# A change to a kernel

A Trainium2 kernel in raw Bass. Each change is traced through the code before it is run; then its result is given, and at the end why.

## The inputs

From the reference program:

~~~python
kernel_name = 'mk_metaformer_d1_conv_nchw2048_r4_f9501d'
_drawn_inputs = setup_inputs
def setup_inputs(seed: int=0):
    np.random.seed(seed)
    _w = jnp.asarray
    def _rec_inputs():
        import jax
        import jax.numpy as jnp
        _gk = jax.random.key(seed)
        x = -0.0003929 + 0.9999 * jax.random.normal(jax.random.fold_in(_gk, 1), (4, 512, 16, 32), jnp.float32)
        return x
    x = _rec_inputs()
    def _L0_conv_setup():
        import jax, jax.numpy as jnp
        import numpy as np
        B, L, H, D = (4, 512, 16, 32)
        KERNEL_SIZES = (3, 7, 15)
        C = H * D
        def _causal_dwconv(x_flat, w):
            k = w.shape[-1]
            return jax.lax.conv_general_dilated(x_flat, w, window_strides=(1,), padding=[(k - 1, 0)], dimension_numbers=('NCH', 'OIH', 'NCH'), feature_group_count=x_flat.shape[1])
        key = jax.random.key(seed)
        k0, k1, k2, k3, k4 = jax.random.split(key, 5)
        x = jax.random.normal(k0, (B, L, H, D), dtype=jnp.float32)
        w3 = jax.random.normal(k1, (C, 1, 3), dtype=jnp.float32) * 0.02
        w7 = jax.random.normal(k2, (C, 1, 7), dtype=jnp.float32) * 0.02
        w15 = jax.random.normal(k3, (C, 1, 15), dtype=jnp.float32) * 0.02
        bound = 1.0 / np.sqrt(3 * D)
        w_mix = jax.random.uniform(k4, (D, 3 * D), dtype=jnp.float32, minval=-bound, maxval=bound)
        return {'x': x, 'w3': w3, 'w7': w7, 'w15': w15, 'w_mix': w_mix}
    _L0_conv_all = _L0_conv_setup()
    _L0_conv_in = {k: v for k, v in _L0_conv_all.items() if k in ('w3', 'w7', 'w15', 'w_mix')}
    del _L0_conv_all
    def _L0_ffn_setup():
        import jax, jax.numpy as jnp
        import numpy as np
        NUM_EXPERTS = 8
        TOP_K = 2
        FFN_DIM = 512
        HIDDEN_DIM = 1024
        key = jax.random.key(seed)
        k0, k1, k2, k3, k4 = jax.random.split(key, 5)
        scale = 0.02
        return {'hidden_states': jax.random.normal(k0, (2, 256, FFN_DIM), dtype=jnp.float32), 'gate_w': jax.random.normal(k1, (NUM_EXPERTS, FFN_DIM), dtype=jnp.float32) * scale, 'w1': jax.random.normal(k2, (NUM_EXPERTS, FFN_DIM, HIDDEN_DIM), dtype=jnp.float32) * scale, 'w2': jax.random.normal(k3, (NUM_EXPERTS, HIDDEN_DIM, FFN_DIM), dtype=jnp.float32) * scale, 'w3': jax.random.normal(k4, (NUM_EXPERTS, FFN_DIM, HIDDEN_DIM), dtype=jnp.float32) * scale}
    _L0_ffn_all = _L0_ffn_setup()
    _L0_ffn_in = {k: v for k, v in _L0_ffn_all.items() if k in ('gate_w', 'w1', 'w2', 'w3')}
    del _L0_ffn_all
    return {'x': x, 'L0_conv_w3': _L0_conv_in['w3'], 'L0_conv_w7': _L0_conv_in['w7'], 'L0_conv_w15': _L0_conv_in['w15'], 'L0_conv_w_mix': _L0_conv_in['w_mix'], 'L0_ffn_gate_w': _L0_ffn_in['gate_w'], 'L0_ffn_w1': _L0_ffn_in['w1'], 'L0_ffn_w2': _L0_ffn_in['w2'], 'L0_ffn_w3': _L0_ffn_in['w3']}
def setup_inputs(seed=0):
    import zlib
    import numpy as np
    out = dict(_drawn_inputs(seed))
    spreads = {}
    factors = {'L0_conv_w3': 4.47, 'L0_conv_w7': 3.127}
    for name, (base, spread) in spreads.items():
        noise = np.random.default_rng([zlib.crc32(name.encode()), seed]).standard_normal(out[name].shape)
        drawn = base * np.exp(spread * noise) if base else spread * noise
        out[name] = jnp.asarray(drawn.astype(out[name].dtype))
    for name, factor in factors.items():
        out[name] = (out[name] * factor).astype(out[name].dtype)
    return out
~~~

## The kernel

This version passes the check below. Parts that the changes do not touch are left out, as marked.

~~~python
from contextlib import ExitStack
import concourse.bass as bass
from concourse import mybir
F32 = mybir.dt.float32
F32R = mybir.dt.float32r
I32 = mybir.dt.int32
ALU = mybir.AluOpType
ACT = mybir.ActivationFunctionType
AX_X = mybir.AxisListType.X
P = 128
NB = 4
L = 512
C = 512
NQ = L // P
D = 32
NBLK = C // D
TAPS = (3, 7, 15)
NS = len(TAPS)
LAGS = tuple(NQ * -(-(k + NQ - 1) // NQ) for k in TAPS)
PAD = max(LAGS) // NQ - 1
CHUNKS = NS * max(LAGS) // NQ
WB = 3
XB = 4
NG = C // P
NT = NB * NG
E = 8
# ... lines 27 to 33 stand in the diff
EPS_T = 1e-5
def metaformer(nc, x, w3c, w7c, w15c, w_mix, gate_w, w1, w2, w3, out):
    taps_dram = (w3c, w7c, w15c)
    x_nat = x.rearrange("b (i q) h w -> b i q (h w)", q=NQ)
    out_nat = out.rearrange("b (i q) h w -> b i q (h w)", q=NQ)
# ... lines 39 to 45 left out
    with ExitStack() as ctx:
        def sb(name, shape, dt=F32, c=ctx):
            return c.enter_context(nc.sbuf_tensor(name, shape, dt))
        def sem(name):
            return ctx.enter_context(nc.semaphore(name))
        xn_dram = nc.dram_tensor("xn_rows", [TOKENS, L], F32, kind="Internal").ap()
        acc_dram = nc.dram_tensor("acc_rows", [TOKENS + P, L], F32, kind="Internal").ap()
        ident = sb("ident", [P, P])
        below = sb("below", [P, P])
        ones = sb("ones", [P, P])
# ... lines 56 to 64 stand in the diff
        gather_at = sb("gather_at", [P, 1], I32)
        add_at = sb("add_at", [P, 1], I32)
        tile_units = sb("tile_units", [1, TILES], I32)
        tile_last = sb("tile_last", [1, TILES], I32)
# ... lines 69 to 83 stand in the diff
            xnT = sb("xnT", [P, NQ, P], c=s)
            xs = sb("xs", [P, NBLK, NB, PAD + P], c=s)
            xs_hi = sb("xs_hi", [P, NBLK, NB, PAD + P], F32R, c=s)
            wc = sb("wc", [P, WB, CHUNKS * P], c=s)
            wc_hi = sb("wc_hi", [P, WB, CHUNKS * P], F32R, c=s)
            taps = [sb(f"taps{n}", [P, NBLK, v], c=s) for n, v in enumerate(LAGS)]
            mixT = sb("mixT", [P, NS, D], c=s)
            xin = sb("xin", [P, 2, NB, NQ, P], c=s)
# ... lines 92 to 102 left out
        with ExitStack() as s:
            w_lo = sb("w_lo", [P, UNITS, 4, 512], F32R, c=s)
            w_hi = sb("w_hi", [P, UNITS, 4, 512], F32R, c=s)
            w_raw = sb("w_raw", [P, UNITS, 4, 512], c=s)
        with ExitStack() as s:
            rows = sb("rows", [P, 2, NG, L], c=s)
            ot = sb("ot", [P, 2, NQ, C], c=s)
        sb("held2", [P, 3 * UNITS * 4 * 512])
# ... lines 111 to 124 stand in the diff
        mom = sb("mom", [P, 2, 6, NBLK])
        st6 = sb("st6", [P, 6])
        mv = sb("mv", [P, 2])
        rstd_t = sb("rstd_t", [P, 1])
        B = [ctx.enter_context(nc.psum_tensor(f"bank{n}", [P, 512], F32)) for n in range(8)]
        x_in = [sem(f"x_in{c}") for c in range(NG)]
        x_blocks = sem("x_blocks")
        taps_in, small_in = sem("taps_in"), sem("small_in")
        copies_ready, taps_ps, taps_out = sem("copies_ready"), sem("taps_ps"), sem("taps_out")
        taps_zeroed, consts = sem("taps_zeroed"), sem("consts")
        pool_step, dve_step = sem("pool_step"), sem("dve_step")
        mix4_ready, small_ps, small_out = sem("mix4_ready"), sem("small_ps"), sem("small_out")
        xt_ps0, xs_out, pads = sem("xt_ps0"), sem("xs_out"), sem("pads")
        mom_ready, mom_ps = sem("mom_ready"), sem("mom_ps")
        var_in, sd_out = sem("var_in"), sem("sd_out")
        xs_norm, xs_hi_out, xs_lo_out = sem("xs_norm"), sem("xs_hi_out"), sem("xs_lo_out")
        last_lo_out = sem("last_lo_out")
        wc_ready, wc_hi_out, wc_lo_out = sem("wc_ready"), sem("wc_hi_out"), sem("wc_lo_out")
        conv_ps, conv_out = sem("conv_ps"), sem("conv_out")
        ct_ps, resid = sem("ct_ps"), sem("resid")
        tok_ps, tok_out, xn_ready = sem("tok_ps"), sem("tok_out"), sem("xn_ready")
        xn_st = [sem(f"xn_st{n}") for n in range(XB)]
        acc_st = [sem(f"acc_st{b}") for b in range(NB)]
        spare_st = sem("spare_st")
# ... lines 149 to 156 stand in the diff
        unit_done = sem("unit_done")
        silu_out, h_out, hT_ps, hT_hi_out, hT_lo_out = (sem("silu_out"), sem("h_out"), sem("hT_ps"),
                                                        sem("hT_hi_out"), sem("hT_lo_out"))
        y_out, y_st = sem("y_out"), sem("y_st")
        all_added = sem("all_added")
        rows_in = [sem("rows_in0"), sem("rows_in1")]
        rows_ps, ot_out = sem("rows_ps"), sem("ot_out")
        out_st = [sem("out_st0"), sem("out_st1")]
        CONSTS = 8
        STEPS = NBLK + 7
        def gb(n):
            return n // NB, n % NB
        def tokens(n):
            g, b = gb(n)
            return X[:, b, 4 * g:4 * g + 4, :, :].rearrange("p k q d -> p (k q d)")
        def col(n):
            g, b = gb(n)
            return NG * b + g
        def high_half(eng, e, k):
            eng.wait_ge(raw_in[k], (e + 1) * 16)
            eng.activation(w_hi[:, k, :, :], w_raw[:, UNITS - 1 - k, :, :], ACT.Copy).then_inc(hi_ready, 1)
        def low_half(eng, e, k):
            eng.wait_ge(hi_ready, e * UNITS + (k + 1))
            eng.tensor_tensor(w_lo[:, k, :, :], w_raw[:, UNITS - 1 - k, :, :], w_hi[:, k, :, :],
                              ALU.subtract).then_inc(lo_ready, 1)
        def taps_view(n):
            at = NBLK * sum(TAPS[:n])
# ... lines 184 to 233 left out
        def _(pool):
            steps = [0]
            def then_next(ins):
                steps[0] += 1
                ins.then_inc(pool_step, 1)
                pool.wait_ge(pool_step, steps[0])
# ... lines 240 to 243 left out
            pool.affine_select(out=ident[:], in_=ident[:], compare_op=ALU.not_equal, fill=1.0, base=0,
                               pattern=[[-1, P]], channel_multiplier=1).then_inc(consts, 1)
            then_next(pool.memset(same[:], 0.0))
            for a in range(NQ):
                v = same[:].rearrange("p (q m) -> p q m", q=NQ)
                then_next(pool.affine_select(out=v, in_=v, compare_op=ALU.not_equal, fill=1.0 / NQ,
                                             base=-D * a, pattern=[[0, NQ], [-1, D]], channel_multiplier=1))
            pool.memset(ones[:], 1.0).then_inc(consts, 1)
# ... lines 252 to 257 stand in the diff
                parts, at = head_parts(i), 0
                for n in sorted({p[0] for p in parts}):
                    run = [p for p in parts if p[0] == n]
                    nb, v, blk, j = len(run), LAGS[n], run[0][1], run[0][2]
                    ins = pool.tensor_tensor(
                        wc[:, i % WB, at:at + nb * v * D].rearrange("p (b v d) -> p b v d", b=nb, v=v),
                        taps[n][:, blk:blk + nb, ::-1].unsqueeze(3).broadcast_to([P, nb, v, D]),
                        mixT[:, j:j + nb, :].unsqueeze(2).broadcast_to([P, nb, v, D]), ALU.mult)
                    at += nb * v * D
                ins.then_inc(wc_ready, 1)
            pool.wait_ge(taps_out, NS * NQ)
# ... lines 269 to 276 left out
            wc_low(pool, WB)
            x_low(pool, 2)
            multiply_taps(WB + 1)
# ... lines 280 to 306 stand in the diff
                pool.wait_ge(y_out, t1)
                pool.indirect_dma_start(
                    out=acc_dram, out_offset=bass.IndirectOffsetOnAxis(ap=add_at[:, 0:1], axis=0),
                    in_=y[:], in_offset=None, compute_op=ALU.add).then_inc(y_st, 16)
                pool.wait_ge(y_st, added)
            for n in range(XB):
# ... lines 313 to 321 stand in the diff
                with pool.If_ne(live.val, 0):
                    pool_tile(t, pool.snap(t + 1), pool.snap(t * 16 + 16))
                    pool.nop()
            pool.sem_inc(all_added, 1)
        @block.scalar
        def _(act):
# ... lines 328 to 373 left out
            for i in range(2, STEPS):
# ... lines 375 to 377 left out
                if 0 <= n < NT:
# ... lines 379 to 384 left out
                    act.wait_ge(var_in, NG + n + 1)
                    act.activation(rstd_t[:], rstd_t[:], ACT.Sqrt).then_inc(sd_out, 1)
                n = i - 6
                if 0 <= n < NT:
                    act.wait_ge(xn_ready, n + 1)
                    act.dma_start(xn_dram[P * col(n):P * col(n) + P, :],
                                  xnb[:, n % XB, :, :].rearrange("p q i -> p (q i)")).then_inc(xn_st[n % XB], 16)
                    act.wait_ge(xnT_ps, n + 1)
                    if n >= 1:
                        act.wait_ge(logit_ps, n)
                    act.activation(xnT[:].rearrange("p q i -> p (q i)"), B[6][:], ACT.Copy).then_inc(xnT_out, 1)
                if 5 <= i + WB < NBLK:
                    wc_high(i + WB)
# ... lines 398 to 404 stand in the diff
            act.activation(xT_hi[:], B[6][:].rearrange("p (q i) -> p q i", i=P), ACT.Copy).then_inc(xT_hi_out, 1)
            def act_tile(t, e):
                last = act.value_load(tile_last[0:1, bass.ds(t, 1)], min_val=0, max_val=1)
                def next_expert(*ks):
                    with act.If_ne(last.val, 0):
                        for k in ks:
                            act.wait_ge(unit_done, t * UNITS + (k + 1))
                            high_half(act, e + 1, k)
                def silu(j):
                    act.wait_ge(unit_done, t * UNITS + (2 * j + 1))
# ... lines 415 to 425 left out
                act.activation(xT_hi[:], B[6][:].rearrange("p (q i) -> p q i", i=P),
                               ACT.Copy).then_inc(xT_hi_out, 1)
                next_expert(3)
# ... lines 429 to 438 stand in the diff
                with act.If_ne(live.val, 0):
                    act_tile(t, live // UNITS)
                    act.nop()
            for m in range(NT):
                b, g = m // NG, m % NG
# ... lines 444 to 449 left out
        def _(pe):
# ... lines 451 to 454 left out
            for q in range(NQ):
                ins = pe.transpose(B[5][:, P + E * q:P + E * q + E], gatew[:, q::NQ], ident[0:E, 0:E])
# ... lines 457 to 459 left out
            for n in range(NS):
                ins = pe.matmul(taps_view(n), copies[:].rearrange("d q m -> d (q m)"),
# ... lines 462 to 469 left out
            def turn_x(c):
                for b in range(NB):
# ... lines 472 to 474 left out
                    for k in range(4):
                        ins = pe.transpose(B[2 + b][:, P * k:P * k + P],
                                           X[:, b, 4 * c + k, :, :].rearrange("p q d -> p (q d)"), ident[:])
                    ins.then_inc(xt_ps0, 1)
            def conv(i):
# ... lines 480 to 488 left out
                for a, (blk, d) in enumerate(parts):
                    cols, at = slice(P * a, P * a + P), slice(PAD - d, PAD - d + P)
                    pe.matmul(out, wc_hi[:, i % WB, cols], xs_hi[:, blk, :, at], start=(a == 0), stop=False)
                    pe.matmul(out, wc_hi[:, i % WB, cols], xs_lo[:, blk, :, at], start=False, stop=False)
                    ins = pe.matmul(out, wc_lo[:, i % WB, cols], xs_hi[:, blk, :, at],
                                    start=False, stop=(a == len(parts) - 1))
                ins.then_inc(conv_ps, 1)
# ... lines 496 to 499 left out
            moments(1)
            turn_x(3)
            moments(2)
# ... lines 503 to 508 stand in the diff
                n = i - 4
                if 0 <= n < NT:
                    g, b = gb(n)
                    pe.wait_ge(conv_out, 4 * g + 4)
                    if n >= 2:
                        pe.wait_ge(resid, n - 1)
                    for k in range(4):
                        ins = pe.transpose(B[2 + n % 2][:, P * k:P * k + P], cs[:, (4 * g + k) % 8, b, :], ident[:])
                    ins.then_inc(ct_ps, 1)
                n = i - 5
                if 0 <= n < NT:
# ... lines 520 to 523 left out
                    for q in range(NQ):
                        ins = pe.transpose(B[4 + n % 2][:, P * q:P * q + P], xc[:, n % 2, q, :], ident[:])
                    ins.then_inc(tok_ps, 1)
                n = i - 6
                if 0 <= n < NT:
# ... lines 529 to 531 left out
                    for q in range(NQ):
                        ins = pe.transpose(B[6][:, P * q:P * q + P], xnb[:, n % XB, q, :], ident[:])
                    ins.then_inc(xnT_ps, 1)
                n = i - 7
# ... lines 536 to 554 stand in the diff
                    ins = pe.transpose(B[6][:, P * q:P * q + P], xg[:, q, :], ident[:])
                ins.then_inc(xg_ps, 1)
            def product(bank, stat_hi, stat_lo, k, c, start, stop):
# ... lines 558 to 561 left out
            def pe_tile(t, units):
                def up(k):
                    pe.wait_ge(lo_ready, units + k)
                    for c in range(4):
                        ins = product(k, xT_hi[:, c, :], xT_lo[:, c, :], k, c, c == 0, c == 3)
                    ins.then_inc(unit_done, 1)
                def turn_h(j):
                    pe.wait_ge(h_out, t * 2 + (j + 1))
                    for c in range(4):
                        ins = pe.transpose(B[4 + j][:, P * c:P * c + P], h[:, j, P * c:P * c + P], ident[:])
                    ins.then_inc(hT_ps, 1)
                def down(j, chunks):
                    for c in chunks:
                        ins = product(7, hT_hi[:, j, c, :], hT_lo[:, j, c, :], 4 + j, c,
                                      j == 0 and c == 0, j == 1 and c == 3)
# ... lines 577 to 582 stand in the diff
                up(3)
                turn_tokens(t + 2)
                pe.wait_ge(lo_ready, units + 4)
                pe.wait_ge(hT_lo_out, t * 2 + 1)
                if not isinstance(t, int):
# ... lines 588 to 590 left out
                down(0, (2, 3)).then_inc(unit_done, 1)
                pe.wait_ge(lo_ready, units + 5)
                pe.wait_ge(hT_lo_out, t * 2 + 2)
# ... lines 594 to 599 stand in the diff
                    pe_tile(t, units)
            for m in range(NT):
                b, g = m // NG, m % NG
# ... lines 603 to 605 left out
                for q in range(NQ):
                    ins = pe.transpose(B[m % 4][:, P * q:P * q + P], rows[:, b % 2, g, P * q:P * q + P], ident[:])
                ins.then_inc(rows_ps, 1)
        @block.vector
        def _(dve):
            steps = [0]
            def then_next(ins):
                steps[0] += 1
                ins.then_inc(dve_step, 1)
                dve.wait_ge(dve_step, steps[0])
# ... lines 616 to 625 left out
            for n, k in enumerate(TAPS):
                for p in range(NQ):
                    at, rows_p = LAGS[n] - k - p, slice(D * p, D * p + D)
# ... lines 629 to 638 left out
            def row_moments(c):
                for b in range(NB):
                    dve.wait_ge(xs_out, NB * c + b + 1)
                    for k in range(4):
                        ins = dve.bn_stats(bn6[:, NB * k + b, :], xs[:, 4 * c + k, b, PAD:])
# ... lines 644 to 663 left out
            def normalise(c):
# ... lines 665 to 667 left out
                for k in range(4):
                    for b in range(NB):
                        m, v = NB * k + b, xs[:, 4 * c + k, b, PAD:]
                        ins = dve.tensor_scalar(v, v, mean_all[:, m:m + 1], dev[:, m:m + 1], ALU.subtract, ALU.mult)
                ins.then_inc(xs_norm, 1)
# ... lines 673 to 675 left out
            for c in range(NG):
                second_moment(c)
                if c + 2 < NG:
                    to_blocks(c + 2)
                variance(c)
                if c + 1 < NG:
# ... lines 682 to 687 stand in the diff
                    g, b = gb(n)
                    dve.wait_ge(ct_ps, n + 1)
                    if n >= 2:
                        dve.wait_ge(tok_ps, n - 1)
                    dve.tensor_tensor(xc[:, n % 2, :, :].rearrange("p q (k d) -> p k q d", d=D),
                                      B[2 + n % 2][:].rearrange("p (k q d) -> p k q d", q=NQ, d=D),
                                      X[:, b, 4 * g:4 * g + 4, :, :], ALU.add).then_inc(resid, 1)
                n = i - 5
                if 0 <= n < NT:
# ... lines 697 to 699 left out
                    dve.tensor_scalar(rstd_t[:], mv[:, 1:2], EPS_T, None, ALU.add).then_inc(var_in, 1)
                    dve.wait_ge(sd_out, NG + n + 1)
                    then_next(dve.reciprocal(rstd_t[:], rstd_t[:]))
                    if n >= XB:
                        dve.wait_ge(xn_st[n % XB], 16 * (n // XB))
                        dve.wait_ge(xnT_ps, n + 1 - XB)
                    dve.tensor_scalar(xnb[:, n % XB, :, :].rearrange("p q i -> p (q i)"), tokens(n), mv[:, 0:1], rstd_t[:],
# ... lines 707 to 815 stand in the diff
                                  ALU.subtract).then_inc(xT_lo_out, 1)
            def dve_tile(t, e):
                last = dve.value_load(tile_last[0:1, bass.ds(t, 1)], min_val=0, max_val=1)
# ... lines 819 to 822 left out
                def gate_up(j):
                    dve.wait_ge(silu_out, t * 2 + (j + 1))
                    dve.wait_ge(unit_done, t * UNITS + (2 * j + 2))
                    dve.tensor_tensor(h[:, j, :], B[2 * j + 1][:], h[:, j, :], ALU.mult).then_inc(h_out, 1)
                def rest_of_hT(j):
                    dve.wait_ge(hT_hi_out, t * 2 + (j + 1))
                    dve.tensor_tensor(hT_lo[:, j, :, :], B[4 + j][:].rearrange("p (c n) -> p c n", n=P),
                                      hT_hi[:, j, :, :], ALU.subtract).then_inc(hT_lo_out, 1)
# ... lines 831 to 839 left out
            xT_rest(1)
            if POOL_UNITS < UNITS:
# ... lines 842 to 847 stand in the diff
                with dve.If_ne(live.val, 0):
                    dve_tile(t, live // UNITS)
# ... lines 850 to 867 left out
~~~

## The check

Each version is built for the chip and then run in the instruction-level simulator with its race detector on. The run must end, and the outputs must be finite and agree with the reference within bounds. A version can fail by a data race, a semaphore race, a deadlock, NaN or inf, wrong values, a read of memory that it has not written, or a refusal by the build. The simulator fills memory that was never written with NaN and refuses most reads of bytes that still belong to an earlier tile. The race detector takes semaphore waits and drains, with what follows from them, as order. Queue order serves between TensorE's matmuls and transposes, except in the row-tile case below; on another engine it does not order a compute instruction's write after an earlier compute instruction's read, whatever the distance. It also counts as data races, when nothing orders them, two engines on one PSUM bank and 32-partition quadrant, reads included; two matmuls from different row tiles of one tiling mode into one bank and quadrant; and two Pool instructions in which different Q7 cores both read or both write the same 16 partitions, the cores being counted from each operand's start partition. A wait on an engine's compute instruction covers its earlier compute instructions. Most reads of SBUF or PSUM bytes last written under another tensor's name are refused, padding included.

## Change 1, to the kernel above

~~~diff
--- before.py
+++ after.py
@@ -27,7 +27,7 @@
 HID = 1024
 TILES = NT * 2 + E - 1
 SLOT_TILES = TILES + 1
-POOL_UNITS = 5
+POOL_UNITS = 4
 UNITS = 6
 TOKENS = NT * P
 EPS_C = 1e-6
@@ -56,9 +56,9 @@
         iota = sb("iota", [P, P])
         thresholds = sb("thresholds", [P, 16])
         rank8 = sb("rank8", [P, E])
+        earlier = sb("earlier", [P, E, E])
         tokid = sb("tokid", [P, NT])
         spare = sb("spare", [P, SLOT_TILES])
-        gates = sb("gates", [P, 2, NT])
         src_i = sb("src_i", [P, SLOT_TILES], I32)
         dst_i = sb("dst_i", [P, SLOT_TILES], I32)
         slot_gate = sb("slot_gate", [P, SLOT_TILES])
@@ -69,15 +69,23 @@
         with ExitStack() as s:
             X = sb("X", [P, NB, NBLK, NQ, D], c=s)
         with ExitStack() as s:
-            RT = [sb(f"rt{n}", [P, NT, E], c=s) for n in range(12)]
-            small = sb("small", [P, 10, 16], c=s)
-            cmp = sb("cmp", [P, SLOT_TILES * E], c=s)
-            sl_i = sb("sl_i", [P, 2, 2 * NT], I32, c=s)
+            ex = sb("ex", [P, NT, E], c=s)
+            base = sb("base", [P, NT, E], c=s)
+            picked = sb("picked", [P, 2, NT, E], c=s)
+            small = sb("small", [P, 6, 2 * NT], c=s)
+            over = sb("over", [P, E, 16], c=s)
+            ntile, end, start_t = (sb(n, [P, E], c=s) for n in ("ntile", "end", "start_t"))
+            upto = sb("upto", [P, E, E], c=s)
+            passed = sb("passed", [1, SLOT_TILES, E], c=s)
+            te = sb("te", [1, 3, SLOT_TILES], c=s)
+            number = sb("number", [P, 2, SLOT_TILES], c=s)
+            sl_i = sb("sl_i", [P, 3, 2 * NT], I32, c=s)
             sl_f = sb("sl_f", [P, 2, 2 * NT], c=s)
-            ohr = sb("ohr", [P, 2, P], c=s)
-        with ExitStack() as s:
-            sb("held0", [P, 2048 * 2], c=s)
-            oht = sb("oht", [P, 2 * NT, 2, SLOT_TILES], c=s)
+            gate_hi = sb("gate_hi", [P, 2 * NT], F32R, c=s)
+            gate_lo = sb("gate_lo", [P, 2 * NT], c=s)
+            hot = sb("hot", [P, 2 * NT, SLOT_TILES], c=s)
+            hot_token = sb("hot_token", [P, 2 * NT, SLOT_TILES], F32R, c=s)
+            hot_gate = sb("hot_gate", [P, 2 * NT, 2, SLOT_TILES], F32R, c=s)
         sb("held1", [P, NB * NBLK * P])
         with ExitStack() as s:
             xc = sb("xc", [P, 2, NQ, P], c=s)
@@ -111,14 +119,22 @@
         with ExitStack() as s:
             cs = sb("cs", [P, 8, NB, P], c=s)
             xnb = sb("xnb", [P, XB, NQ, P], c=s)
+            masks = sb("masks", [P, 2, NT, E], c=s)
+            running = sb("running", [P, NT + 1, E], c=s)
+            top1 = sb("top1", [P, NT], c=s)
+            rest, sel = (sb(n, [P, NG, E], c=s) for n in ("rest", "sel"))
+            top2, pick = (sb(n, [P, NG], c=s) for n in ("top2", "pick"))
         with ExitStack() as s:
-            h = sb("h", [P, 2, 512], c=s)
+            row_hot = sb("row_hot", [P, 2 * NT, P], F32R, c=s)
+        with ExitStack() as s:
             hT_hi = sb("hT_hi", [P, 2, 4, P], F32R, c=s)
             hT_lo = sb("hT_lo", [P, 2, 4, P], F32R, c=s)
+            y = sb("y", [P, L], c=s)
+            sb("held_row_hot", [P, 1536], c=s)
             xg = sb("xg", [P, NQ, P], c=s)
             xT_hi = sb("xT_hi", [P, NQ, P], F32R, c=s)
             xT_lo = sb("xT_lo", [P, NQ, P], F32R, c=s)
-            y = sb("y", [P, L], c=s)
+            h = sb("h", [P, 2, 512], c=s)
         sb("held3", [P, 26 * 256])
         gateT = sb("gateT", [P, NQ, E])
         bn6 = sb("bn6", [P, NBLK, 6])
@@ -149,8 +165,9 @@
         gather_index, add_index = sem("gather_index"), sem("add_index")
         xnT_ps, xnT_out, logit_ps = sem("xnT_ps"), sem("xnT_out"), sem("logit_ps")
         ex_in, ex_out = sem("ex_in"), sem("ex_out")
-        mask_ready, count_ps, onehot, src_ps = sem("mask_ready"), sem("count_ps"), sem("onehot"), sem("src_ps")
-        routed = sem("routed")
+        mask_ready, count_ps = sem("mask_ready"), sem("count_ps")
+        rows_hot, slot_ps, gates_hot, gate_ps = sem("rows_hot"), sem("slot_ps"), sem("gates_hot"), sem("gate_ps")
+        src_ready, tables_ready, gate_ready = sem("src_ready"), sem("tables_ready"), sem("gate_ready")
         raw_in = [sem(f"raw_in{k}") for k in range(UNITS)]
         hi_ready, lo_ready = sem("hi_ready"), sem("lo_ready")
         xg_in, xg_ps, xT_hi_out, xT_lo_out = sem("xg_in"), sem("xg_ps"), sem("xT_hi_out"), sem("xT_lo_out")
@@ -252,6 +269,13 @@
             pool.wait_ge(consts, 2)
             pool.affine_select(out=below[:], in_=ones[:], compare_op=ALU.is_gt, fill=0.0, base=0,
                                pattern=[[1, P]], channel_multiplier=-1).then_inc(consts, 1)
+            flat = dict(allow_small_or_imprecise_dtypes=True)
+            pool.iota(iota[:], pattern=[[1, P]], base=0, channel_multiplier=0, **flat).then_inc(consts, 1)
+            pool.iota(thresholds[:], pattern=[[P, 16]], base=0, channel_multiplier=0, **flat).then_inc(consts, 1)
+            pool.iota(rank8[:], pattern=[[-1, E]], base=E, channel_multiplier=0, **flat).then_inc(consts, 1)
+            pool.iota(spare[:], pattern=[[0, SLOT_TILES]], base=TOKENS + 1, channel_multiplier=1,
+                      **flat).then_inc(consts, 1)
+            pool.iota(tokid[:], pattern=[[P, NG], [C, NB]], base=1, channel_multiplier=1, **flat).then_inc(consts, 1)
             def multiply_taps(i):
                 if i >= WB:
                     pool.wait_ge(conv_ps, i - WB + 1)
@@ -280,27 +304,20 @@
             wc_low(pool, WB + 1)
             for i in range(EARLY, NBLK):
                 multiply_taps(i)
-            flat = dict(allow_small_or_imprecise_dtypes=True)
-            pool.iota(iota[:], pattern=[[1, P]], base=0, channel_multiplier=0, **flat).then_inc(consts, 1)
-            pool.iota(thresholds[:], pattern=[[P, 16]], base=0, channel_multiplier=0, **flat).then_inc(consts, 1)
-            pool.iota(rank8[:], pattern=[[-1, E]], base=E, channel_multiplier=0, **flat).then_inc(consts, 1)
-            pool.iota(spare[:], pattern=[[0, SLOT_TILES]], base=TOKENS + 1, channel_multiplier=1,
-                      **flat).then_inc(consts, 1)
-            pool.iota(tokid[:], pattern=[[P, NT]], base=1, channel_multiplier=1, **flat).then_inc(consts, 1)
             pool.wait_ge(logit_ps, NT)
             for k in range(POOL_UNITS):
                 low_half(pool, 0, k)
-            def gather():
+            def gather(index):
                 pool.indirect_dma_start(
                     out=xg[:].rearrange("p q i -> p (q i)"), out_offset=None, in_=xn_dram,
-                    in_offset=bass.IndirectOffsetOnAxis(ap=gather_at[:, 0:1], axis=0)).then_inc(xg_in, 16)
+                    in_offset=bass.IndirectOffsetOnAxis(ap=index, axis=0)).then_inc(xg_in, 16)
             def pool_tile(t, t1, added):
                 pool.wait_ge(xg_ps, t1)
-                pool.wait_ge(routed, 2)
+                pool.wait_ge(src_ready, 1)
                 pool.tensor_copy(gather_at[:], src_i[:, bass.ds(t1, 1)]).then_inc(gather_index, 1)
                 pool.wait_ge(xn_st[XB - 1], 16 * NT // XB)
                 pool.wait_ge(gather_index, t1)
-                gather()
+                gather(gather_at[:, 0:1])
                 pool.tensor_copy(add_at[:], dst_i[:, bass.ds(t, 1)]).then_inc(add_index, 1)
                 pool.wait_ge(spare_st, 16)
                 pool.wait_ge(add_index, t1)
@@ -313,9 +330,9 @@
                 pool.wait_ge(xn_st[n], 16 * NT // XB)
             for b in range(NB):
                 pool.wait_ge(acc_st[b], 16 * NG)
-            pool.wait_ge(routed, 2)
-            then_next(pool.tensor_copy(gather_at[:], src_i[:, 0:1]))
-            gather()
+            pool.wait_ge(src_ready, 1)
+            gather(src_i[:, 0:1])
+            pool.wait_ge(tables_ready, 1)
             pool_tile(0, 1, 16)
             with pool.Fori(1, TILES) as t:
                 live = pool.value_load(tile_units[0:1, bass.ds(t, 1)], min_val=0, max_val=UNITS * E)
@@ -398,7 +415,7 @@
             for k in range(2):
                 high_half(act, 0, k)
             act.wait_ge(ex_in, 1)
-            act.activation(RT[1][:], RT[1][:], ACT.Exp).then_inc(ex_out, 1)
+            act.activation(ex[:], ex[:], ACT.Exp).then_inc(ex_out, 1)
             for k in range(2, UNITS):
                 high_half(act, 0, k)
             act.wait_ge(xg_ps, 1)
@@ -429,10 +446,13 @@
                 hi(1)
                 next_expert(4)
                 act.wait_ge(unit_done, t * UNITS + UNITS)
-                if not isinstance(t, int):
+                if isinstance(t, int):
+                    act.wait_ge(gate_ready, 1)
+                else:
                     act.wait_ge(y_st, t * 16)
                 act.activation(y[:].rearrange("p (q i) -> p q i", i=P), B[7][:].rearrange("p (i q) -> p q i", q=NQ), ACT.Copy, scale=slot_gate[:, bass.ds(t, 1)]).then_inc(y_out, 1)
                 next_expert(5)
+            act.wait_ge(tables_ready, 1)
             act_tile(0, 0)
             with act.Fori(1, TILES) as t:
                 live = act.value_load(tile_units[0:1, bass.ds(t, 1)], min_val=0, max_val=UNITS * E)
@@ -503,6 +523,15 @@
             conv(0)
             moments(3)
             conv(1)
+            def count(g):
+                pe.wait_ge(consts, CONSTS)
+                pe.wait_ge(mask_ready, g + 1)
+                for at, weights in ((P, below), (2 * P, ones)):
+                    for j in range(2):
+                        ins = pe.matmul(B[7][:, at + NG * E * g:at + NG * E * (g + 1)], weights[:],
+                                        masks[:, j, NG * g:NG * g + NG, :].rearrange("p t e -> p (t e)"),
+                                        start=(j == 0), stop=(j == 1))
+                ins.then_inc(count_ps, 1)
             for i in range(2, STEPS):
                 if i < NBLK:
                     conv(i)
@@ -536,19 +565,26 @@
                 if 0 <= n < NT:
                     pe.wait_ge(xnT_out, n + 1)
                     for q in range(NQ):
-                        ins = pe.matmul(B[7][:, E * col(n):E * col(n) + E], xnT[:, q, :], gateT[:, q, :],
+                        ins = pe.matmul(B[7][:, E * n:E * n + E], xnT[:, q, :], gateT[:, q, :],
                                         start=(q == 0), stop=(q == NQ - 1))
                     ins.then_inc(logit_ps, 1)
-            pe.wait_ge(mask_ready, 1)
-            pe.wait_ge(consts, CONSTS)
-            masks = RT[6][:].rearrange("p t e -> p (t e)")
-            pe.matmul(B[0][:, 0:P], below[:], masks, start=True, stop=True)
-            pe.matmul(B[1][:, 0:P], ones[:], masks, start=True, stop=True).then_inc(count_ps, 1)
+                n = i - 12
+                if n >= 0 and n % NG == 0:
+                    count(n // NG)
+            count(NG - 1)
             for a in range(2 * NT):
-                pe.wait_ge(onehot, a + 1)
-                ins = pe.matmul(B[2][:, 0:2 * SLOT_TILES], ohr[:, a % 2, :], oht[:, a, :, :].rearrange("p v t -> p (v t)"),
+                if a % 8 == 0:
+                    pe.wait_ge(rows_hot, a // 8 + 1)
+                ins = pe.matmul(B[2][:, 0:SLOT_TILES], row_hot[:, a, :], hot_token[:, a, :],
                                 start=(a == 0), stop=(a == 2 * NT - 1))
-                ins.then_inc(src_ps, 1)
+            ins.then_inc(slot_ps, 1)
+            def slot_weights():
+                pe.wait_ge(gates_hot, 1)
+                for a in range(2 * NT):
+                    ins = pe.matmul(B[5][:, 0:2 * SLOT_TILES], row_hot[:, a, :],
+                                    hot_gate[:, a, :, :].rearrange("p v t -> p (v t)"),
+                                    start=(a == 0), stop=(a == 2 * NT - 1))
+                ins.then_inc(gate_ps, 1)
             def turn_tokens(n):
                 pe.wait_ge(xg_in, n * 16)
                 for q in range(NQ):
@@ -577,6 +613,8 @@
                     return ins
                 pe.wait_ge(xT_lo_out, t + 1)
                 up(0)
+                if isinstance(t, int):
+                    slot_weights()
                 up(1)
                 up(2)
                 turn_h(0)
@@ -594,6 +632,7 @@
                 down(1, range(4)).then_inc(unit_done, 1)
             turn_tokens(1)
             pe_tile(0, 1)
+            pe.wait_ge(tables_ready, 1)
             with pe.Fori(1, TILES) as t:
                 units = pe.value_load(tile_units[0:1, bass.ds(t, 1)], min_val=0, max_val=UNITS * E)
                 with pe.If_ne(units.val, 0):
@@ -682,6 +721,32 @@
                     row_moments(c + 1)
                 normalise(c)
             x_low(dve, NG - 1)
+            def pick_first(values, biggest, mask):
+                ranks = rank8[:].unsqueeze(1).broadcast_to([P, NG, E])
+                then_next(dve.tensor_tensor(sel[:], values, biggest.unsqueeze(2).broadcast_to([P, NG, E]), ALU.is_equal))
+                then_next(dve.tensor_tensor(sel[:], sel[:], ranks, ALU.mult))
+                then_next(dve.tensor_reduce(pick[:], sel[:], AX_X, ALU.max))
+                ins = dve.tensor_tensor(mask, ranks, pick[:].unsqueeze(2).broadcast_to([P, NG, E]), ALU.is_equal)
+                return ins
+            def mask_group(g):
+                tiles = slice(NG * g, NG * g + NG)
+                lg = B[7][:, NG * E * g:NG * E * (g + 1)].rearrange("p (t e) -> p t e", e=E)
+                dve.wait_ge(logit_ps, NG * (g + 1))
+                then_next(dve.tensor_reduce(top1[:, tiles], lg, AX_X, ALU.max))
+                then_next(pick_first(lg, top1[:, tiles], masks[:, 0, tiles, :]))
+                then_next(dve.scalar_tensor_tensor(out=rest[:], in0=masks[:, 0, tiles, :], scalar=-3.0e38, in1=lg,
+                                                   op0=ALU.mult, op1=ALU.add))
+                then_next(dve.tensor_reduce(top2[:], rest[:], AX_X, ALU.max))
+                pick_first(rest[:], top2[:], masks[:, 1, tiles, :]).then_inc(mask_ready, 1)
+            def count_group(g):
+                dve.wait_ge(count_ps, g + 1)
+                for n in range(NG * g, NG * g + NG):
+                    then_next(dve.tensor_tensor(running[:, n + 1, :], running[:, n, :],
+                                                B[7][:, 2 * P + E * n:2 * P + E * n + E], ALU.add))
+            dve.memset(running[:, 0, :], 0.0)
+            dve.wait_ge(consts, CONSTS)
+            then_next(dve.tensor_tensor(earlier[:], rank8[:].unsqueeze(1).broadcast_to([P, E, E]),
+                                        rank8[:].unsqueeze(2).broadcast_to([P, E, E]), ALU.is_gt))
             for i in range(EARLY - WB, STEPS):
                 n = i - 4
                 if 0 <= n < NT:
@@ -707,109 +772,82 @@
                                       ALU.subtract, ALU.mult).then_inc(xn_ready, 1)
                 if EARLY <= i + WB < NBLK:
                     wc_low(dve, i + WB)
-            lg, ex, p, m1, m2, rest, both, before, base, sel = (RT[k][:] for k in range(10))
-            scan = (RT[10][:], RT[11][:])
-            def wide(v):
-                return v.unsqueeze(2).broadcast_to([P, NT, E])
-            ranks = rank8[:].unsqueeze(1).broadcast_to([P, NT, E])
-            top, total, rsum, p1, p2, psum2, pick = (small[:, k, :] for k in range(7))
-            cnt, ntile, end = (small[:, 7 + k, 0:E] for k in range(3))
-            start_t = small[:, 7, E:2 * E]
-            dve.wait_ge(logit_ps, NT)
+                n = i - 11
+                if n >= 0 and n % NG == 0:
+                    mask_group(n // NG)
+                n = i - 13
+                if n >= 0 and n % NG == 0:
+                    count_group(n // NG)
+            mask_group(NG - 1)
+            count_group(NG - 1)
             for b in range(2):
                 dve.wait_ge(acc_st[b], 16 * NG)
-            dve.wait_ge(consts, CONSTS)
-            then_next(dve.tensor_copy(lg, B[7][:, 0:NT * E].rearrange("p (t e) -> p t e", e=E)))
-            then_next(dve.tensor_reduce(top, lg, AX_X, ALU.max))
-            dve.tensor_tensor(ex, lg, wide(top), ALU.subtract).then_inc(ex_in, 1)
-            def pick_first(values, biggest, mask):
-                then_next(dve.tensor_tensor(sel, values, wide(biggest), ALU.is_equal))
-                then_next(dve.tensor_tensor(sel, sel, ranks, ALU.mult))
-                then_next(dve.tensor_reduce(pick, sel, AX_X, ALU.max))
-                then_next(dve.tensor_tensor(mask, ranks, wide(pick), ALU.is_equal))
-            pick_first(lg, top, m1)
-            then_next(dve.scalar_tensor_tensor(out=rest, in0=m1, scalar=-3.0e38, in1=lg, op0=ALU.mult, op1=ALU.add))
-            then_next(dve.tensor_reduce(top, rest, AX_X, ALU.max))
-            pick_first(rest, top, m2)
-            dve.tensor_tensor(both, m1, m2, ALU.add).then_inc(mask_ready, 1)
-            dve.wait_ge(ex_out, 1)
-            then_next(dve.tensor_reduce(total, ex, AX_X, ALU.add))
-            then_next(dve.reciprocal(rsum, total))
-            then_next(dve.tensor_tensor(p, ex, wide(rsum), ALU.mult))
-            for mask, pk in ((m1, p1), (m2, p2)):
-                then_next(dve.tensor_tensor(sel, p, mask, ALU.mult))
-                then_next(dve.tensor_reduce(pk, sel, AX_X, ALU.add))
-            then_next(dve.tensor_tensor(psum2, p1, p2, ALU.add))
-            then_next(dve.reciprocal(psum2, psum2))
-            dve.tensor_tensor(gates[:, 0, :], p1, psum2, ALU.mult)
-            then_next(dve.tensor_tensor(gates[:, 1, :], p2, psum2, ALU.mult))
-            dve.wait_ge(count_ps, 1)
-            whole = B[1][:, 0:NT * E].rearrange("p (t e) -> p t e", e=E)
-            dve.memset(scan[0][:, 0:1, :], 0.0)
-            then_next(dve.tensor_copy(scan[0][:, 1:, :], whole[:, 0:NT - 1, :]))
-            a = 0
-            for sft in (1, 2, 4, 8):
-                dve.tensor_copy(scan[1 - a][:, 0:sft, :], scan[a][:, 0:sft, :])
-                then_next(dve.tensor_tensor(scan[1 - a][:, sft:, :], scan[a][:, sft:, :],
-                                            scan[a][:, 0:NT - sft, :], ALU.add))
-                a = 1 - a
-            then_next(dve.tensor_tensor(cnt, scan[a][:, NT - 1, :], whole[:, NT - 1, :], ALU.add))
-            over = cmp[:, 0:E * 16].rearrange("p (e k) -> p e k", k=16)
-            then_next(dve.tensor_tensor(over, cnt.unsqueeze(2).broadcast_to([P, E, 16]),
+            cnt = running[:, NT, :]
+            then_next(dve.tensor_tensor(over[:], cnt.unsqueeze(2).broadcast_to([P, E, 16]),
                                         thresholds[:].unsqueeze(1).broadcast_to([P, E, 16]), ALU.is_gt))
-            then_next(dve.tensor_reduce(ntile, over, AX_X, ALU.add))
-            then_next(dve.tensor_scalar(ntile, ntile, 1.0, None, ALU.max))
-            then_next(dve.tensor_copy(end, ntile))
-            for e in range(1, E):
-                then_next(dve.tensor_tensor(end[:, e:e + 1], end[:, e:e + 1], end[:, e - 1:e], ALU.add))
-            then_next(dve.tensor_tensor(start_t, end, ntile, ALU.subtract))
-            then_next(dve.tensor_tensor(before, B[0][:, 0:NT * E].rearrange("p (t e) -> p t e", e=E), scan[a], ALU.add))
-            then_next(dve.scalar_tensor_tensor(out=base, in0=start_t.unsqueeze(1).broadcast_to([P, NT, E]),
-                                               scalar=float(P), in1=before, op0=ALU.mult, op1=ALU.add))
-            for j, mask in enumerate((m1, m2)):
-                then_next(dve.tensor_tensor(sel, base, mask, ALU.mult))
-                then_next(dve.tensor_reduce(p1, sel, AX_X, ALU.add))
-                then_next(dve.tensor_copy(sl_i[:, 1, NT * j:NT * j + NT], p1))
-            then_next(dve.tensor_scalar(sl_i[:, 0, :], sl_i[:, 1, :], 7, None, ALU.arith_shift_right))
-            then_next(dve.tensor_copy(sl_f[:, 0, :], sl_i[:, 0, :]))
-            then_next(dve.tensor_scalar(sl_i[:, 0, :], sl_i[:, 1, :], P - 1, None, ALU.bitwise_and))
-            then_next(dve.tensor_copy(sl_f[:, 1, :], sl_i[:, 0, :]))
+            dve.tensor_tensor(base[:], B[7][:, P:2 * P].rearrange("p (t e) -> p t e", e=E), running[:, 0:NT, :], ALU.add)
+            then_next(dve.tensor_reduce(ntile[:], over[:], AX_X, ALU.add))
+            then_next(dve.tensor_scalar(ntile[:], ntile[:], 1.0, None, ALU.max))
+            then_next(dve.tensor_tensor(upto[:], earlier[:], ntile[:].unsqueeze(1).broadcast_to([P, E, E]), ALU.mult))
+            then_next(dve.tensor_reduce(start_t[:], upto[:], AX_X, ALU.add))
+            then_next(dve.scalar_tensor_tensor(out=base[:], in0=start_t[:].unsqueeze(1).broadcast_to([P, NT, E]),
+                                               scalar=float(P), in1=base[:], op0=ALU.mult, op1=ALU.add))
+            then_next(dve.tensor_tensor(picked[:], masks[:], base[:].unsqueeze(1).broadcast_to([P, 2, NT, E]), ALU.mult))
+            slot = small[:, 5, :]
+            then_next(dve.tensor_reduce(slot, picked[:].rearrange("p j t e -> p (j t) e"), AX_X, ALU.add))
+            then_next(dve.tensor_copy(sl_i[:, 2, :], slot))
+            dve.tensor_scalar(sl_i[:, 0, :], sl_i[:, 2, :], 7, None, ALU.arith_shift_right)
+            then_next(dve.tensor_scalar(sl_i[:, 1, :], sl_i[:, 2, :], P - 1, None, ALU.bitwise_and))
+            then_next(dve.tensor_copy(sl_f[:], sl_i[:, 0:2, :]))
+            def hot_rows(k):
+                pairs = slice(8 * k, 8 * k + 8)
+                dve.tensor_tensor(row_hot[:, pairs, :], iota[:].unsqueeze(1).broadcast_to([P, 8, P]),
+                                  sl_f[:, 1, pairs].unsqueeze(2).broadcast_to([P, 8, P]), ALU.is_equal).then_inc(rows_hot, 1)
             for b in range(2, NB):
                 dve.wait_ge(acc_st[b], 16 * NG)
-            hot, weighted = oht[:, :, 0, :], oht[:, :, 1, :]
-            then_next(dve.tensor_tensor(hot, iota[:, 0:SLOT_TILES].unsqueeze(1).broadcast_to([P, 2 * NT, SLOT_TILES]),
+            then_next(dve.tensor_tensor(hot[:], iota[:, 0:SLOT_TILES].unsqueeze(1).broadcast_to([P, 2 * NT, SLOT_TILES]),
                                         sl_f[:, 0, :].unsqueeze(2).broadcast_to([P, 2 * NT, SLOT_TILES]), ALU.is_equal))
-            then_next(dve.tensor_tensor(weighted, hot, gates[:].rearrange("p j t -> p (j t)").unsqueeze(2)
-                                        .broadcast_to([P, 2 * NT, SLOT_TILES]), ALU.mult))
-            for j in range(2):
-                ins = dve.tensor_tensor(hot[:, NT * j:NT * j + NT, :], hot[:, NT * j:NT * j + NT, :],
-                                        tokid[:].unsqueeze(2).broadcast_to([P, NT, SLOT_TILES]), ALU.mult)
-            then_next(ins)
-            for a in range(2 * NT):
-                if a >= 2:
-                    dve.wait_ge(src_ps, a - 1)
-                dve.tensor_scalar(ohr[:, a % 2, :], iota[:], sl_f[:, 1, a:a + 1], None,
-                                  ALU.is_equal).then_inc(onehot, 1)
-            passed = cmp[0:1, :].rearrange("p (t e) -> p t e", e=E)
-            then_next(dve.tensor_tensor(passed, iota[0:1, 0:SLOT_TILES].unsqueeze(2).broadcast_to([1, SLOT_TILES, E]),
+            dve.tensor_tensor(hot_token[:].rearrange("p (j n) t -> p j n t", j=2),
+                              hot[:].rearrange("p (j n) t -> p j n t", j=2),
+                              tokid[:].unsqueeze(1).unsqueeze(3).broadcast_to([P, 2, NT, SLOT_TILES]), ALU.mult)
+            for k in range(2 * NT // 8):
+                hot_rows(k)
+            then_next(dve.tensor_tensor(end[:], start_t[:], ntile[:], ALU.add))
+            then_next(dve.tensor_tensor(passed[:], iota[0:1, 0:SLOT_TILES].unsqueeze(2).broadcast_to([1, SLOT_TILES, E]),
                                         end[0:1, :].unsqueeze(1).broadcast_to([1, SLOT_TILES, E]), ALU.is_ge))
-            te = sl_f[0:1, :, :].rearrange("p a n -> p (a n)")[:, 0:SLOT_TILES]
-            then_next(dve.tensor_reduce(te, passed, AX_X, ALU.add))
-            flag, units = cmp[0:1, 0:TILES], cmp[0:1, P:P + TILES]
-            dve.tensor_scalar(flag, te[:, 0:TILES], float(E), None, ALU.is_lt)
-            then_next(dve.tensor_scalar(units, te[:, 0:TILES], float(UNITS), 1.0, ALU.mult, ALU.add))
-            dve.tensor_tensor(tile_units[:], units, flag, ALU.mult)
-            then_next(dve.tensor_scalar(te, te, float(E - 1), None, ALU.min))
-            dve.tensor_tensor(tile_last[:], te[:, 1:], te[:, 0:TILES], ALU.subtract).then_inc(routed, 1)
-            dve.wait_ge(src_ps, 2 * NT)
-            number, empty = cmp[:, 0:SLOT_TILES], cmp[:, P:P + SLOT_TILES]
-            dve.tensor_copy(slot_gate[:], B[2][:, SLOT_TILES:2 * SLOT_TILES])
-            then_next(dve.tensor_copy(number, B[2][:, 0:SLOT_TILES]))
-            dve.tensor_scalar(src_i[:], number, 1.0, 0.0, ALU.subtract, ALU.max)
-            then_next(dve.tensor_scalar(empty, number, 0.0, None, ALU.is_equal))
-            then_next(dve.tensor_tensor(empty, empty, spare[:], ALU.mult))
-            dve.scalar_tensor_tensor(out=dst_i[:], in0=number, scalar=-1.0, in1=empty,
-                                     op0=ALU.add, op1=ALU.add).then_inc(routed, 1)
+            expert, live, units = (te[:, k, :] for k in range(3))
+            then_next(dve.tensor_reduce(expert, passed[:], AX_X, ALU.add))
+            dve.wait_ge(slot_ps, 1)
+            dve.tensor_scalar(src_i[:], B[2][:, 0:SLOT_TILES], 1.0, 0.0, ALU.subtract, ALU.max).then_inc(src_ready, 1)
+            then_next(dve.tensor_scalar(number[:, 1, :], B[2][:, 0:SLOT_TILES], 0.0, None, ALU.is_equal))
+            dve.tensor_scalar(live, expert, float(E), None, ALU.is_lt)
+            dve.tensor_tensor(number[:, 1, :], number[:, 1, :], spare[:], ALU.mult)
+            then_next(dve.tensor_scalar(units, expert, float(UNITS), 1.0, ALU.mult, ALU.add))
+            dve.tensor_tensor(tile_units[:], units[:, 0:TILES], live[:, 0:TILES], ALU.mult)
+            then_next(dve.tensor_scalar(expert, expert, float(E - 1), None, ALU.min))
+            dve.tensor_tensor(tile_last[:], expert[:, 1:], expert[:, 0:TILES], ALU.subtract)
+            dve.scalar_tensor_tensor(out=dst_i[:], in0=B[2][:, 0:SLOT_TILES], scalar=-1.0, in1=number[:, 1, :],
+                                     op0=ALU.add, op1=ALU.add).then_inc(tables_ready, 1)
+            dve.tensor_tensor(ex[:], B[7][:, 0:P].rearrange("p (t e) -> p t e", e=E),
+                              top1[:].unsqueeze(2).broadcast_to([P, NT, E]), ALU.subtract).then_inc(ex_in, 1)
+            total, rsum, psum2 = (small[:, k, 0:NT] for k in range(3))
+            pk, gate = (small[:, k, :] for k in (3, 4))
+            dve.wait_ge(ex_out, 1)
+            then_next(dve.tensor_reduce(total, ex[:], AX_X, ALU.add))
+            then_next(dve.reciprocal(rsum, total))
+            then_next(dve.tensor_tensor(ex[:], ex[:], rsum.unsqueeze(2).broadcast_to([P, NT, E]), ALU.mult))
+            then_next(dve.tensor_tensor(picked[:], masks[:], ex[:].unsqueeze(1).broadcast_to([P, 2, NT, E]), ALU.mult))
+            then_next(dve.tensor_reduce(pk, picked[:].rearrange("p j t e -> p (j t) e"), AX_X, ALU.add))
+            then_next(dve.tensor_tensor(psum2, pk[:, 0:NT], pk[:, NT:], ALU.add))
+            then_next(dve.reciprocal(psum2, psum2))
+            then_next(dve.tensor_tensor(gate.rearrange("p (j t) -> p j t", j=2), pk.rearrange("p (j t) -> p j t", j=2),
+                                        psum2.unsqueeze(1).broadcast_to([P, 2, NT]), ALU.mult))
+            then_next(dve.tensor_copy(gate_hi[:], gate))
+            then_next(dve.tensor_tensor(gate_lo[:], gate, gate_hi[:], ALU.subtract))
+            for v, half in enumerate((gate_hi, gate_lo)):
+                ins = dve.tensor_tensor(hot_gate[:, :, v, :], hot[:],
+                                        half[:].unsqueeze(2).broadcast_to([P, 2 * NT, SLOT_TILES]), ALU.mult)
+            ins.then_inc(gates_hot, 1)
             def xT_rest(n):
                 dve.wait_ge(xT_hi_out, n)
                 dve.tensor_tensor(xT_lo[:], B[6][:].rearrange("p (q i) -> p q i", i=P), xT_hi[:],
@@ -842,6 +880,9 @@
                 dve.wait_ge(lo_ready, POOL_UNITS)
             for k in range(POOL_UNITS, UNITS):
                 low_half(dve, 0, k)
+            dve.wait_ge(gate_ps, 1)
+            then_next(dve.tensor_copy(slot_gate[:], B[5][:, SLOT_TILES:2 * SLOT_TILES]))
+            dve.tensor_tensor(slot_gate[:], slot_gate[:], B[5][:, 0:SLOT_TILES], ALU.add).then_inc(gate_ready, 1)
             dve_tile(0, 0)
             with dve.Fori(1, TILES) as t:
                 live = dve.value_load(tile_units[0:1, bass.ds(t, 1)], min_val=0, max_val=UNITS * E)
~~~

### Trace

1. The diff, hunk by hunk.
- `POOL_UNITS` 5 to 4. It sets the split of `low_half`.
- `earlier` [P,E,E] added; `gates` removed.
- The `RT`/`small`/`cmp`/`oht` group becomes `ex` … `hot_gate`, in the bytes that overlay `X`.
- `masks`, `running`, `top1`, `rest`, `sel`, `top2`, `pick` join the stack with `cs`/`xnb`. `row_hot` overlays `cs`; `y` and `h` change places.
- Semaphores: `onehot`, `src_ps` and `routed` go. `rows_hot`, `slot_ps`, `gates_hot`, `gate_ps`, `src_ready`, `tables_ready` and `gate_ready` come.
- Pool: five iotas move ahead of the tap work. `tokid` follows the order of n. `gather(index)` waits on `src_ready`.
- ACT: `ex` replaces `RT[1]`; tile 0 waits for `gate_ready`; `tables_ready` precedes the value loads.
- PE: `count(g)` inside the step loop writes B[7] columns 128:384. Logits go to B[7] columns 8n. Slot products go to B[2], gate products to B[5].
- DVE: `mask_group` and `count_group` run inside the step loop and read B[7]. The routing is rewritten.

2. Constants first. `consts` gets 1 from `ident`, 1 from `ones`, 1 from `below` and 5 from the iotas, which is 8 and equals `CONSTS`. The iotas come before the first `dve.wait_ge(consts, CONSTS)`, and nothing printed ahead of them needs DVE's step loop.

3. Does the step loop deadlock? STEPS = 16 + 7 = 23, so i runs to 22.
- DVE runs `mask_group` at i = 11, 15, 19 and once after the loop; `count_group` at i = 13, 17, 21 and once after.
- PE runs `count` at i = 12, 16, 20 and once after.
- `mask_group(0)` at DVE i=11 wants `logit_ps` 4. Logit n sits at PE i = n+7, so that is PE i=10.
- `count(0)` at PE i=12 wants `mask_ready` 1 from DVE i=11. `count_group(0)` at DVE i=13 wants PE i=12.

Each wait points at an earlier step on the printed lines. The last trip (`mask_group(3)`, `logit_ps` 16, PE i=22) goes the same way. No cycle is visible.

4. Is accumulation in B[7] damaged? The Trainium skill's PSUM page says a starting matmul clears the written-bits of the whole bank in its quadrants. Each logit group (q = 0..3) and each count pair (j = 0, 1) is issued contiguously on PE. No second group starts inside an open one, so finished columns keep their data.

5. Does DVE read B[7] while PE writes it? The old code waited `dve.wait_ge(logit_ps, NT)` before its first read of the logits in B[7], so all logits were in. That wait is removed. Now `mask_group(0)` waits only for `logit_ps` 4, then reads B[7] columns 0:32 in `tensor_reduce`, `is_equal` and `scalar_tensor_tensor`. PE goes on to logits 4, 5, … in B[7], over all 128 partitions. Columns differ, but the PSUM page makes bank and quadrant the unit of collision, reads included, and the check counts such a pair unless it is ordered.

6. Can indirect waits order logits 4 and 5 against `mask_group(0)`?
- Logit 4: ACT's xnT copy of n=5, in ACT i=11, waits `logit_ps` 5, and ACT then runs `wc_high(14)`. DVE i=11 runs `wc_low(dve, 14)` before `mask_group(0)`. If that helper waits on `wc_hi_out`, whose body is left out, logit 4 is covered.
- Logit 5 is at PE i=12. It waits `xnT_out` 6 from ACT i=11. Earlier in PE i=12, the n=6 transpose reads `xnb` from DVE i=11, written before `mask_group(0)`.
- `count(0)`, which waits for `mask_ready`, is issued after logit 5 in the same PE step, so it cannot hold logit 5 back.

No printed wait makes DVE see `logit_ps` 6 before that read either.

7. The same question for `count_group(0)`, where the weight helper plays no part: i=13 gives i+WB = 16, which fails `< NBLK`. DVE waits for `count_ps` 1, fired at the end of PE i=12, and reads B[7] columns 256:288 in four adds, 8 columns each.
- PE i=13 then issues logit 6 into B[7] columns 48:56. Its gate is `xnT_out` 7 from ACT i=12.
- That copy needs `logit_ps` 6 and `xnT_ps` 7, neither of which follows from DVE's read.
- Earlier in PE i=13, the residual and normalised rows come from DVE i=12 at the latest.

PE therefore need not wait for DVE's read.

8. Can DVE be behind logit 6 instead? In DVE i=13 the wait on `sd_out` is for n=8. ACT issues that square root in ACT i=13 before its copy of n=7, which is the one waiting for `logit_ps` 7. The printed `ct_ps` wait is for n=9, whose transposes stand ahead of logit 6 in PE i=13. `xnT_ps` is awaited at n+1-XB = 5. None of these proves that logit 6 has finished. The pair is unordered in both directions.

9. Could the left-out lines hide the order? A back edge would have to be a signal issued after `count_group(0)`'s reads and awaited by PE, directly or through another engine, before logit 6. The adds use `then_next`, which raises `dve_step`, DVE's own counter. The logit block is printed whole and waits only on `xnT_out`. Normal pipeline signals of DVE i=14 come too late for PE i=13.

10. The remaining places, briefly.
- Overlay of `X`: `ex` through `sl_f` take roughly 6.5 KiB, and `hot` ends near 12 KiB, within the first two batches' 16 KiB. Writes there follow `acc_st[0]` and `acc_st[1]`. `hot_token` crosses into batch 2, but after the waits for b = 2, 3.
- `row_hot` is 32·128·4 = 16 KiB over `cs` of 8·4·128·4 = 16 KiB, last read by PE transposes that DVE has awaited through `ct_ps`. `masks` lies beyond it.
- `slot_weights` writes B[5] before `turn_h(1)`. DVE reads it after `gate_ps` and before its tile 0, whose `gate_up(1)` gates that transpose through `h_out`.
- `dst_i` is read after `tables_ready`, and `slot_gate` after `gate_ready`.

11. Weighing. Arithmetic, semaphore counts and space hold where printed. The fault met first is the sharing of bank 7: DVE reads finished groups while PE writes later logits into the same bank and quadrants, with logit 5 against `mask_group(0)` and logit 6 against `count_group(0)` unordered. The forecast is a data race on PSUM.

Verdict before the run: it fails with a data race (chance of passing: 6 in 100).

### Result

The version failed with a data race.

~~~text
PsumBankConflict: PSUM bank conflict (core 0): PE WRITE(bank7) and the earlier DVE READ(bank7) both use PSUM bank 7, partitions 0-31, and nothing orders them: the earlier instruction is DVE instruction #270 and engine PE is only synchronized with DVE instructions through #263.
Prior Instruction I-2743 : DVE TensorScalarPtr wait:S[dve_step]>=59 out=[dt.float32@rest_set:[[32, 128], [1, 32]]] in=[dt.float32@masks_set:[[256, 128], [1, 32]], -300000000000000000000000000000000000000, dt.float32@bank7_set:[[512, 128], [1, 32]]] op0=AluOpType.mult reverse0=False op1=AluOpType.add reverse1=False apply_transpose=False is_tensor_scalar_addr=False is_scalar_tensor_tensor=True is_tensor_tensor_scan=False negate_second_output=False  update:S[dve_step]++1
Current Instruction I-1555 :  PE Matmult wait:S[xnT_out]>=6 out=[dt.float32@bank7_set+40:[[512, 128], [1, 8]]] in=[dt.float32@gateT_set:[[32, 128], [1, 8]], dt.float32@xnT_set:[[512, 128], [1, 128]]] start_tensor_calc=True stop_tensor_calc=False tile_size=(128, 128) tile_position=(0, 0) 
~~~

## Trying a fix

Step 6 found this fault and step 7 its twin. The message's PE write at `bank7_set+40` is logit 5, waiting only for `xnT_out` 6; the DVE read #270 is `mask_group(0)` writing `rest`. PE has seen DVE only through #263. Each bank-7 read needs a window closed on both sides.

~~~diff
--- before.py
+++ after.py
@@ -169,4 +169,5 @@
         rows_hot, slot_ps, gates_hot, gate_ps = sem("rows_hot"), sem("slot_ps"), sem("gates_hot"), sem("gate_ps")
         src_ready, tables_ready, gate_ready = sem("src_ready"), sem("tables_ready"), sem("gate_ready")
+        counted = sem("counted")
         raw_in = [sem(f"raw_in{k}") for k in range(UNITS)]
         hi_ready, lo_ready = sem("hi_ready"), sem("lo_ready")
@@ -565,4 +566,8 @@
                 if 0 <= n < NT:
                     pe.wait_ge(xnT_out, n + 1)
+                    if n > NG and n % NG == 1:
+                        pe.wait_ge(mask_ready, n // NG)
+                    if n > NG and n % NG == 3:
+                        pe.wait_ge(counted, n // NG)
                     for q in range(NQ):
                         ins = pe.matmul(B[7][:, E * n:E * n + E], xnT[:, q, :], gateT[:, q, :],
@@ -732,5 +737,5 @@
                 tiles = slice(NG * g, NG * g + NG)
                 lg = B[7][:, NG * E * g:NG * E * (g + 1)].rearrange("p (t e) -> p t e", e=E)
-                dve.wait_ge(logit_ps, NG * (g + 1))
+                dve.wait_ge(logit_ps, min(NG * (g + 1) + 1, NT))
                 then_next(dve.tensor_reduce(top1[:, tiles], lg, AX_X, ALU.max))
                 then_next(pick_first(lg, top1[:, tiles], masks[:, 0, tiles, :]))
@@ -741,7 +746,12 @@
             def count_group(g):
                 dve.wait_ge(count_ps, g + 1)
+                dve.wait_ge(logit_ps, min(NG * (g + 1) + 3, NT))
                 for n in range(NG * g, NG * g + NG):
-                    then_next(dve.tensor_tensor(running[:, n + 1, :], running[:, n, :],
-                                                B[7][:, 2 * P + E * n:2 * P + E * n + E], ALU.add))
+                    ins = dve.tensor_tensor(running[:, n + 1, :], running[:, n, :],
+                                            B[7][:, 2 * P + E * n:2 * P + E * n + E], ALU.add)
+                    if n < NG * g + NG - 1:
+                        then_next(ins)
+                ins.then_inc(counted, 1)
+                dve.wait_ge(counted, g + 1)
             dve.memset(running[:, 0, :], 0.0)
             dve.wait_ge(consts, CONSTS)
~~~

DVE reads masks after logits 4, 8, 12 and counts after logits 6, 10, 14; PE holds the next logit until `mask_ready` or `counted`. The last groups follow logit 15 and `count(3)`. Each PE wait at step i needs DVE step i-1, whose new waits need PE step i-1, so no cycle shows. Left-out helper waits and a later fault in the rewritten routing are the remaining risks; a pass is more likely than not. Chance of passing: 80 in 100.

The patched version passed the check.

The pass confirms the windows at bank 7: each loop read of logits or counts is fenced on both sides. It is a cure in simulation, not run on a chip. The `counted` hunks were not tested apart from the `mask_ready` ones. Given up is some overlap: TensorE holds logits 5, 9, 13 and 7, 11, 15 for DVE, and DVE waits for one more logit than its old waits already covered: 8 and 12 before the mask reads, and 6, 10 and 14 before the count reads, since `count_ps` already stood behind logits 5, 9 and 13. The early masks and counts stay.

## Why change 1 failed

The rule comes from the check and from the Trainium skill's PSUM page: two engines on one PSUM bank and 32-partition quadrant must be ordered, reads and disjoint columns included. Before the change `dve.wait_ge(logit_ps, NT)` kept DVE's first read of the logits in bank 7 behind all sixteen logits, and the counts had banks of their own.

A chip is exposed too. The PSUM page measured colliding accesses at disjoint columns of one bank and quadrant, giving `PSUM_COLLISION` and wrong data when they overlap in time. Overlap here was not run on a chip.

The trace in hindsight. Step 6 decided it, and it rightly placed `count(0)` after logit 5.

Step 6's remark on logit 4 rested on the left-out body of `wc_low` and was marked so; the message names logit 5. The pair of steps 7 and 8, logit 6 against `count_group(0)`, follows from printed lines but was never reported, since the failing run stopped earlier. The patched version orders it: DVE waits for `logit_ps` 7 before the read, and TensorE waits for `counted` 1 before logit 7.

To carry over. When a single wait for all results in a PSUM bank becomes per-group waits inside a pipelined loop, check that each TensorE write to that bank in the same 32-partition quadrants is ordered either before or after the other engine's read, even at different columns.
